# A change to a kernel

A Trainium2 kernel in raw Bass. Each change is traced through the code before it is run; then its result is given, and at the end why.

## The inputs

From the reference program:

~~~python
kernel_name = 'mk_adaln_ffn_d4_seqx_r4_9a1552'
~~~

The reference program's inputs, by name, type and shape:

~~~text
x: float32 [4, 512, 512]
fside_BxSxS_0: float32 [4, 512, 512]
cond_512: float32 [4, 128]
L0_cond_w: float32 [512]
L0_cond_u: float32 [512]
L0_ffn_w_router: float32 [512, 16]
L0_ffn_we1: float32 [16, 512, 256]
L0_ffn_we3: float32 [16, 512, 256]
L0_ffn_we2: float32 [16, 256, 512]
L0_ffn_ws1: float32 [512, 1024]
L0_ffn_ws3: float32 [512, 1024]
L0_ffn_ws2: float32 [1024, 512]
L1_cond_w: float32 [512]
L1_cond_u: float32 [512]
L1_ffn_w_router: float32 [512, 128]
L1_ffn_w_gate: float32 [512, 2048]
L1_ffn_w_up: float32 [512, 2048]
L1_ffn_w_down: float32 [256, 512]
L1_ffn_amplitudes: float32 [128, 8, 2]
L1_ffn_expert_scale: float32 [128]
L1_ffn_shared_w_gate: float32 [512, 512]
L1_ffn_shared_w_up: float32 [512, 512]
L1_ffn_shared_w_down: float32 [512, 512]
L2_cond_w: float32 [512]
L2_cond_u: float32 [512]
L2_ffn_w1: float32 [2048, 512]
L2_ffn_b1: float32 [2048]
L2_ffn_w2: float32 [512, 2048]
L2_ffn_b2: float32 [512]
L3_cond_w: float32 [512]
L3_cond_u: float32 [512]
L3_ffn_w_gate: float32 [2048, 512]
L3_ffn_w_up: float32 [2048, 512]
L3_ffn_w_down: float32 [512, 2048]
~~~

## The kernel

This version passes the check below. Parts that the changes do not touch are left out, as marked.

~~~python
import concourse.bass as bass
from concourse import mybir
F32 = mybir.dt.float32
F32R = mybir.dt.float32r
BF16 = mybir.dt.bfloat16
FP8 = mybir.dt.float8e4
U32 = mybir.dt.uint32
ALU = mybir.AluOpType
ACT = mybir.ActivationFunctionType
AX = mybir.AxisListType
RADD = bass.bass_isa.ReduceOp.add
P = 128
D = 512
C = D // P
NB = 4
S = 512
T = NB * S
Q = S // P
E0, K0 = 16, 4
E1, KB, K1 = 128, 8, 4
HU = 256
# ... lines 22 to 24 left out
BLOCK = 32
MAGIC = 12582912.0
# ... lines 27 to 32 stand in the diff
def alone(engine, passed):
    engine.nop().then_inc(passed, 1)
def adaln_ffn_kernel(nc, A, out):
    place = [16512]
    def sb(name, shape, dt, at=None):
        size = 1
        for k in shape[1:]:
            size *= k
        size *= {F32: 4, F32R: 4, U32: 4, BF16: 2, FP8: 1}[dt]
        size = (size + 31) // 32 * 32
        if at is None:
            at = place[0]
            place[0] += size
        return nc.alloc_sbuf_tensor_at(name, shape, dt, offset=at)
    def sem(name):
        return nc.alloc_semaphore(name)
# ... lines 49 to 54 stand in the diff
    wq_gate = dram("wq_gate", [F, D], BF16)
    wq_up = dram("wq_up", [F, D], BF16)
    wq_down = dram("wq_down", [F, D], BF16)
    wq1 = dram("wq1", [F, D], BF16)
    wq2 = dram("wq2", [F, D], BF16)
    XT = sb("XT", [P, C, T], F32)
    ident = sb("ident", [P, P], F32)
# ... lines 62 to 68 stand in the diff
    wmean = sb("wmean", [P, 2], F32)
    both = place[0]
    Z = [sb("Zh", [P, C, T], F32R), sb("Zl", [P, C, T], F32R)]
    w1_at = place[0] + 2 * 6 * 2 * HU * 4
    W = [[sb(f"W{u}{p}", [P, 6, 2 * HU], F32R) for p in "hl"] for u in range(2)]
# ... lines 74 to 76 left out
    nat = [sb(f"nat{u}", [P, Q, D], F32, at=g_at + u * Q * D * 4) for u in range(2)]
    Ssum = sb("Ssum", [P, 2, T], F32, at=g_at)
# ... lines 79 to 84 left out
    pw = sb("pw", [P, D // BLOCK], F32)
    iv = sb("iv", [P, D // BLOCK], F32)
# ... lines 87 to 104 stand in the diff
        n = 4
        for k in shape[1:]:
            n *= k
        here[0] += (n + 31) // 32 * 32
        return t
    condb = ax("condb", [P, NB * P])
    wv_in = ax("w_in", [P, 4, C])
    uv_in = ax("u_in", [P, 4, C])
    tf = ax("tf", [P, NB])
# ... lines 114 to 119 stand in the diff
    prb = [ax(f"prb{b}", [P, Q, E1 + 4]) for b in range(NB)]
    lg_at = here[0]
    rep = ax("rep", [P, Q, E1 + 4])
    cwt = ax("cwt", [P, Q, P])
    cw0 = ax("cw0", [P, P])
    cwT = ax("cwT", [P, S])
    ckT = ax("ckT", [KB, S])
    here[0] = max(here[0], lg_at + NB * S * 4)
    lgT = [sb(f"lgT{b}", [P, S], F32, at=lg_at + b * S * 4) for b in range(NB)]
    top = ax("top", [P, Q, 8])
    mx = ax("mx", [P, NB, Q])
    sm = ax("sm", [P, Q])
    rs = ax("rs", [P, Q])
    s4 = ax("s4", [P, Q])
    r4 = ax("r4", [P, Q])
    es = ax("es", [P, E1])
    amp = ax("amp", [P, KB, 2])
    mix = ax("mix", [P, KB])
    mixn = ax("mixn", [P, KB])
    mixs = ax("mixs", [P, 2])
# ... lines 140 to 176 left out
    bank = [nc.alloc_psum_tensor(f"bank{i}", [P, 512], F32) for i in range(8)]
    hbk = [[bank[0], bank[1]], [bank[2], bank[3]]]
# ... lines 179 to 181 left out
    s_passed = {e: sem(f"s_passed_{e}") for e in ("dve", "act", "pool", "sp")}
    s_small = sem("s_small")
    s_id = sem("s_id")
    s_tab = sem("s_tab")
# ... lines 186 to 188 left out
    s_fev = sem("s_fev")
    s_xev = sem("s_xev")
    s_fst = [sem("s_fst0"), sem("s_fst1")]
# ... lines 192 to 204 stand in the diff
    s_sgm = sem("s_sgm")
    s_zm = sem("s_zm")
# ... lines 207 to 332 left out
    LAYS = {0: 0, 1: 1, 2: 2, 4: 3, 5: 4, 6: 5}
# ... lines 334 to 359 left out
    def tail_sp(sp):
        sp.wait_ge(s_x, ALLX)
        sp.wait_ge(s_wst, 16 * 80)
        def load_ratio(l, dst, i, done):
            b, q = i // Q, i % Q
            src = ratios[l, b * C:(b + 1) * C, :, q * P:(q + 1) * P].rearrange("c p t -> p c t")
            sp.dma_start(dst[:, :, :], src).then_inc(done, 16)
# ... lines 367 to 374 left out
        for k, (dst, src) in enumerate([(w2T, rows(wq2)), (gT, wq_gate), (uT, wq_up), (dT, rows(wq_down))]):
            sp.dma_start_transpose(dst[:, :, :], src).then_inc(s_wT, 16)
# ... lines 377 to 390 left out
    def tail_dve(v):
        v.wait_ge(s_x, ALLX)
        v.memset(magic[:, :], MAGIC).then_inc(s_mg, 1)
        def body(t, slot, stages):
# ... lines 395 to 404 left out
            def quantise_z():
# ... lines 406 to 412 left out
                v.tensor_scalar(qz[:, :], tq[:, :], MAGIC, 127.0, ALU.subtract, ALU.min).then_inc(s_qz, 1)
# ... lines 414 to 418 left out
            if "B" in stages:
                for k in range(HC):
                    v.wait_ge(s_hp, HC * i + k + 1)
                    hk = hh[:, k * D:(k + 1) * D]
                    v.scalar_tensor_tensor(hk, bh[k % 2][:, :], sb2[:, 4:5], b1b[:, k * D:(k + 1) * D], ALU.mult, ALU.add).then_inc(s_hv, 1)
# ... lines 424 to 431 left out
                v.reciprocal(stB[:, 12:13], stB[:, 5:6]).then_inc(s_hs, 1)
                own_b(v.tensor_scalar(stB[:, 7:8], stB[:, 5:6], wmean[:, 1:2], None, ALU.mult))
            for k in range(HC):
# ... lines 435 to 440 left out
                if "C" in stages and k == 0:
# ... lines 442 to 450 left out
                    v.reciprocal(bz[3][:, :], bz[2][:, :]).then_inc(s_bz, 1)
                if "E" in stages and k == 0:
                    v.wait_ge(s_op3, e + 1)
                    v.tensor_tensor(tile_x(e), chan(bo), tile_x(e), ALU.add).then_inc(s_yo, 1)
# ... lines 455 to 458 left out
                if "B" in stages and k < 2:
# ... lines 460 to 462 left out
                    v.tensor_scalar(qh[:, part], hh[:, part], MAGIC, 127.0, ALU.subtract, ALU.min).then_inc(s_qh, 1)
# ... lines 464 to 467 left out
            if "D" in stages:
# ... lines 469 to 474 left out
                v.reciprocal(bi[3][:, :], bi[2][:, :]).then_inc(s_m3, 1)
# ... lines 476 to 490 left out
            if "B" in stages:
                v.wait_ge(s_op2, i + 1)
                v.scalar_tensor_tensor(tile_x(i), chan(bo), stB[:, 7:8], tile_x(i), ALU.mult, ALU.add).then_inc(s_x2, 1)
        passes(v, body)
    def tail_act(act):
# ... lines 496 to 498 left out
        def begin(n):
# ... lines 500 to 503 left out
            for c4 in range(C):
                last = act.activation(xcol[:, c4, :], XT[:, c4, bass.ds(n * P, P)], ACT.Identity, bias=b2c[:, c4:c4 + 1])
            last.then_inc(s_xc, 1)
        def body(t, slot, stages):
# ... lines 508 to 510 left out
            if "A" in stages:
# ... lines 512 to 515 left out
                act.activation(tile_x(a), chan(bx), ACT.Copy).then_inc(s_xk, 1)
# ... lines 517 to 523 left out
            for k in range(HC):
# ... lines 525 to 528 left out
                if "E" in stages and k in (0, 2):
                    u = k // 2
                    act.wait_ge(s_t8, 2 * e + u + 1)
                    act.activation(ibT[:, u * HT:(u + 1) * HT, :].rearrange("p c t -> p (c t)"), bf(bq), ACT.Copy).then_inc(s_e8, 1)
            if "D" in stages:
                act.activation(warm[:, 1:2], magic[:, 0:1], ACT.Silu)
            for k in range(HC):
# ... lines 536 to 539 left out
                if "B" in stages and k < 2:
                    part = slice(k * HH, (k + 1) * HH)
                    act.wait_ge(s_hs, i + 1)
                    act.activation(hh[:, part], hh[:, part], ACT.Identity, bias=magic[:, 0:1], scale=stB[:, 12:13]).then_inc(s_ht, 1)
            if "A" in stages:
                act.wait_ge(s_t3, a + 1)
                act.activation(qzT[:, :, :].rearrange("p c t -> p (c t)"), bf(bq)[:, 0:D], ACT.Copy).then_inc(s_e3, 1)
            if "C" in stages:
                act.wait_ge(s_t6, c + 1)
                act.activation(mzT[:, :, :].rearrange("p c t -> p (c t)"), bf(bz_t)[:, 0:D], ACT.Copy).then_inc(s_e6, 1)
            if "B" in stages:
                for u in range(2):
                    act.wait_ge(s_t4, 2 * i + u + 1)
                    act.activation(qhT[:, u * HT:(u + 1) * HT, :].rearrange("p c t -> p (c t)"), bf((bq, bz_t)[u]), ACT.Copy).then_inc(s_e4, 1)
            act.activation(warm[:, 0:1], magic[:, 0:1], ACT.Sigmoid)
        passes(act, body)
    def tail_pool(g):
        g.wait_ge(s_x, ALLX)
        half = slice(NI // 2, NI)
        def ratio_mult(n, slot):
            g.wait_ge(s_sg2, n + 1)
            g.wait_ge(s_r2[slot], 8 * (n - slot) + 16)
            g.tensor_tensor(z2T[:, :, :], z2T[:, :, :], r2[slot][:, :, :], ALU.mult).then_inc(s_z2, 1)
# ... lines 563 to 584 left out
    def tail_pe(pe):
# ... lines 586 to 590 left out
        def body(t, slot, stages):
# ... lines 592 to 599 left out
            for k in range(HC):
# ... lines 601 to 615 left out
                if "C" in stages and k == 1:
# ... lines 617 to 620 left out
                    pe.wait_ge(s_r3[1 - slot], 8 * (c - (1 - slot)) + 16)
                    turn(lambda n: r3[1 - slot][:, n, :], C, bx, ident, s_t5)
            if "E" in stages:
                pe.wait_ge(s_wT, 16 * 5)
                pe.wait_ge(s_x2, min(t, NT) if isinstance(t, int) else t)
# ... lines 626 to 668 left out
    def _(sp):
        vec = lambda name: A[name].rearrange("(c p) -> p c", p=P)
        with nc.allow_non_contiguous_dma("channel tables, once"):
            sp.dma_start(condb[:, :], A["cond_512"].rearrange("(o b) k -> o (b k)", o=1).to_broadcast([P, NB * P])).then_inc(s_small, 16)
# ... lines 673 to 675 left out
        def portion(parts, r, q, slot):
            at_least(sp, s_wlo, q - 1)
            if not isinstance(q, int):
                alone(sp, s_passed["sp"])
            for where, src in parts[r]:
                dst = raw[slot][:, where:where + 1, :] if isinstance(where, int) else raw[slot][:, :, where]
                sp.dma_start(dst, src).then_inc(s_raw[slot], 16)
# ... lines 683 to 687 left out
        def load_batch(b):
            for kind in range(2):
                at_least(sp, s_tr, 8 * (b - 1) + 4 * (kind + 1))
                sp.dma_start(nat[kind][:, :, :], src_of[kind][b].rearrange("(q p) d -> p q d", p=P)).then_inc(s_nat[kind], 16)
        load_batch(0)
        unit(shared0_pool(0), 0, 0, 2)
        load_batch(1)
# ... lines 695 to 701 stand in the diff
                portion(w_parts(shared0_pool(0)), 2, 2, 0)
        for u in range(1, 3):
# ... lines 704 to 711 stand in the diff
            pick = lambda w: w[bass.ds(e, 1)].rearrange("o d h -> (o d) h")
            return (pick(A["L0_ffn_we1"]), pick(A["L0_ffn_we3"]), pick(A["L0_ffn_we2"]))
        def store_cw(b):
            sp.wait_ge(s_rev[2], b + 1)
            for q in range(Q):
                sp.dma_start(cw_rows[:, b * S + q * P:b * S + (q + 1) * P], cwT[32 * q:32 * q + E0, 0:P]).then_inc(s_cst, 16)
# ... lines 718 to 726 left out
        def along(j, s8):
            first = sum(len(ALONG[s]) for s in range(s8))
            for k, (kind, name, a) in enumerate(ALONG[s8]):
# ... lines 730 to 732 left out
                alone(sp, s_passed["sp"])
                at_least(sp, s_ab, N_AB * j + idx - n_mx)
                alone(sp, s_passed["sp"])
                sp.dma_start(wt[:, :], w_rows[name].rearrange("(i p) f -> i p f", p=P)[bass.ds(2 * j + a, 1)].rearrange("o p f -> (o p) f")).then_inc(s_wt, 16)
                if kind == "mx":
                    sp.wait_ge(s_wq, N_MX * j + n_mx + 1)
                    alone(sp, s_passed["sp"])
                    sp.dma_start(w_to[name].rearrange("(i p) f -> i p f", p=P)[bass.ds(2 * j + a, 1)].rearrange("o p f -> (o p) f"), wo[:, :]).then_inc(s_wst, 16)
        def cw_load(rows, row, tt, n, slot):
            sp.wait_ge(s_g, 2 * n - 2 * CW_SLOTS + 2)
            alone(sp, s_passed["sp"])
            src = rows[bass.ds(row, 1), tt * S:(tt + 1) * S].to_broadcast([P, S])
            sp.dma_start(cwb[slot][:, :], src).then_inc(s_cwb[slot], 16)
        def ahead_cw(rows, n0, j, s8, last):
            m8 = s8 + 1
            if m8 < 8 or not last:
                cw_load(rows, 2 * (j + m8 // 8) + m8 % 8 // 4, m8 % 4, n0 + 8 * j + m8, m8 % CW_SLOTS)
        portion(w_parts(expert_pool(1)), 0, 15, 1)
        cw_load(cw_rows, 0, 0, 16, 0)
        def expert_pair(j, last):
# ... lines 753 to 760 stand in the diff
                    portion(w_parts(pool), tt, 15 + 6 * nj + 3 * par + tt, (15 + 3 * par + tt) % 2)
                ahead_cw(cw_rows, 16, j, s8, last)
                if s8 - 1 in LAYS:
                    k = LAYS[s8 - 1]
                    sp.wait_ge(s_rat, NB * C + 6 * j + k + 1)
                    sp.dma_start(ratios[k % 3, bass.ds(2 * j + k // 3, 1)].rearrange("o p f -> (o p) f"), ro[k % 2][:, :]).then_inc(s_rst[k % 2], 16)
                along(j, s8)
        expert_pair(0, False)
        with sp.Fori(1, E0 // 2 - 1) as j:
            expert_pair(j, False)
        expert_pair(E0 // 2 - 1, True)
        sp.wait_ge(s_rst[0], 16 * 24)
        sp.wait_ge(s_rst[1], 16 * 24)
        def load_ratios1(lo, hi):
            for i in range(lo, hi):
                if i >= 2:
                    sp.wait_ge(s_zm, NB * C + i - 1)
                sp.dma_start(ro[i % 2][:, :], ratios[0, i]).then_inc(s_rld[i % 2], 16)
# ... lines 779 to 787 left out
        sp.wait_ge(s_kt[0], 16 * 8)
        sp.dma_start(rw_raw[:, :, :], A["L1_ffn_w_router"].rearrange("(c p) e -> p c e", p=P)).then_inc(s_rwl, 16)
        sp.dma_start(es[:, :], A["L1_ffn_expert_scale"].rearrange("(o e) -> o e", o=1).to_broadcast([P, E1])).then_inc(s_rwl, 16)
# ... lines 791 to 801 left out
        def base_pair(j, last, name, first):
            for s8 in range(8):
                ahead_cw(ck_rows, NK, j, s8, last)
                nj, npar, ntt = j + (s8 + 1) // 8, (s8 + 1) % 8 // 4, (s8 + 1) % 4
                if ntt < 2 and not (last and s8 in (3, 4, 7)):
                    q = PQK + 4 * nj + 2 * npar + 2 + ntt
                    portion(w_parts(base_pool(2 * nj + npar + 1)), ntt, q, ntt % 2)
                elif last and s8 == 4:
# ... lines 810 to 813 left out
                view = lambda w: w.rearrange("(i p) f -> i p f", p=P)[bass.ds(8 * (j - first) + s8, 1)].rearrange("o p f -> (o p) f")
                sp.wait_ge(s_wq, 48 + 8 * j + s8)
                alone(sp, s_passed["sp"])
                sp.dma_start(wt[:, :], view(w_rows[name])).then_inc(s_wt, 16)
                sp.wait_ge(s_wq, 48 + 8 * j + s8 + 1)
                alone(sp, s_passed["sp"])
# ... lines 820 to 823 left out
        sp.wait_ge(s_wst, 16 * (48 + 8 * (HALF_PAIRS + 1)))
        sp.dma_start_transpose(w1T[:, :, :], wq1).then_inc(s_wT, 16)
# ... lines 826 to 856 stand in the diff
        v.tensor_reduce(tf[:, :], condb[:, :].rearrange("p (b k) -> p b k", k=P), AX.X, ALU.add).then_inc(s_tab, 1)
        v.wait_ge(s_taba, 3)
        v.tensor_scalar(hb_[:, :], tf[:, :], 0.5, 0.5, ALU.mult, ALU.add).then_inc(s_tab, 1)
        v.tensor_scalar(cb4[:, :], tf[:, :], 0.2, 0.8, ALU.mult, ALU.add).then_inc(s_tab, 1)
        v.wait_ge(s_tab, 3)
# ... lines 862 to 894 stand in the diff
            if ready is not None:
                v.wait_ge(s_scw, ready)
                v.tensor_tensor(sg[m][:, :], sg[m][:, :], hbk[m][1][:, :], ALU.mult).then_inc(s_g, 1)
            else:
                v.wait_ge(s_silu, 2 * n + m + 1)
                v.scalar_tensor_tensor(sg[m][:, :], sg[m][:, :], scale, hbk[m][1][:, :], ALU.mult, ALU.mult).then_inc(s_g, 1)
        def add_out(n, tt):
            for d in range(C):
                v.wait_ge(s_o, 4 * n + d + 1)
                xt = XT[:, d, tt * S:(tt + 1) * S]
                v.tensor_tensor(xt, xt, obk[d][:, :], ALU.add).then_inc(s_x, 1)
        def step(n, tt, scale, cnt=None, out=True):
            for m in range(2):
                gate(n, m, scale, None if cnt is None else 2 * cnt + m + 1)
            if out:
                add_out(n - 1, (tt - 1) % 4)
        def shared_units(u0, nu, scale, first, more=None):
            for u in range(nu):
                for tt in range(4):
                    step(4 * (u0 + u) + tt, tt, scale, out=not (first and u == 0 and tt == 0))
# ... lines 915 to 921 left out
        def router(layer, E):
# ... lines 923 to 932 left out
            v.tensor_tensor(RW[1][:, :, 0:E], rw_raw[:, :, 0:E], RW[0][:, :, 0:E].bitcast(F32), ALU.subtract).then_inc(s_rw, 1)
# ... lines 934 to 940 left out
            for b in range(NB):
# ... lines 942 to 945 left out
                v.tensor_tensor(prb[b][:, :, 0:E], lg, mx[:, b, :].rearrange("p (q o) -> p q o", o=1).to_broadcast([P, Q, E]), ALU.subtract).then_inc(s_lgs, 1)
                mine(v.memset(prb[b][:, :, E:E + 4], -5.0))
        def choose(layer, E, b):
# ... lines 949 to 964 left out
            mine(v.tensor_reduce(s4[:, :], cw, AX.X, ALU.add))
            if layer:
                mine(v.tensor_scalar(s4[:, :], s4[:, :], 1e-8, None, ALU.add))
            mine(v.reciprocal(r4[:, :], s4[:, :]))
            if layer:
                mine(v.tensor_tensor(cw, cw, wide(r4), ALU.mult))
                v.tensor_tensor(cw, cw, es[:, :].rearrange("p (o e) -> p o e", o=1).to_broadcast([P, Q, E]), ALU.mult).then_inc(s_cwd, 1)
# ... lines 972 to 975 left out
        sh = 1.0 / (K0 + 1.0)
        shared_units(0, 2, sh, True)
# ... lines 978 to 985 stand in the diff
            def own(ins):
                k[0] += 1
# ... lines 988 to 990 left out
            wide = lambda t: t[:, :].rearrange("p (n o) -> p n o", o=1).to_broadcast([P, D // BLOCK, BLOCK])
# ... lines 992 to 994 left out
            own(v.reciprocal(iv[:, :], sc[:, :]))
# ... lines 996 to 999 left out
            own(v.tensor_tensor(wv[:, :], wv[:, :], wt[:, :], ALU.add))
            own(v.tensor_tensor(wv[:, :], wv[:, :], wt[:, :], ALU.subtract))
            at_least(v, s_wst, 16 * mxn)
            v.tensor_tensor(blocks(wo), blocks(wv), wide(sc), ALU.mult).then_inc(s_wq, 1)
        def expert_pair(j):
            for s8 in range(8):
# ... lines 1006 to 1008 left out
                gate(n, 0, None, 2 * cnt + 1)
# ... lines 1010 to 1027 stand in the diff
                    if kind == "mx":
                        n_mx = sum(x[0] == "mx" for x in ALONG_FLAT[:first + k])
                        mx_tile(10 * j + first + k, N_MX * j + n_mx)
        expert_pair(0)
        with v.Fori(1, E0 // 2) as j:
# ... lines 1033 to 1035 left out
        v.tensor_reduce(absall[:, :], abssum[:, :, :], AX.X, ALU.add).then_inc(s_ws, 1)
# ... lines 1037 to 1039 left out
        v.reciprocal(wscale[:, :], wmean[:, :]).then_inc(s_ws, 1)
        v.wait_ge(s_ws, 3)
        def z_batch(b):
            for i in range(b * C, (b + 1) * C):
                v.wait_ge(s_rld[i % 2], 16 * (i // 2 + 1))
                v.wait_ge(s_zs, i + 1)
                z = zs[i % C][:, :]
                v.tensor_tensor(z, z, ro[i % 2][:, :], ALU.mult).then_inc(s_zm, 1)
# ... lines 1048 to 1055 left out
        def base_pair(j, which):
            for s8 in range(8):
# ... lines 1058 to 1060 left out
                for m in range(2):
# ... lines 1062 to 1064 left out
                    v.tensor_tensor(st, st, sg[m][:, :], ALU.add).then_inc(s_sadd, 1)
                v.wait_ge(s_wt, 16 * (80 + 8 * j + s8 + 1))
                base = MXD * 48 + 2 * (8 * j + s8)
                v.tensor_scalar(wt[:, :], wt[:, :], wscale[:, which:which + 1], 1.0, ALU.mult, ALU.min).then_inc(s_wd, 1)
                v.wait_ge(s_wd, base + 1)
                v.tensor_scalar(wt[:, :], wt[:, :], -1.0, MAGIC, ALU.max, ALU.add).then_inc(s_wd, 1)
                v.wait_ge(s_wd, base + 2)
                v.wait_ge(s_wst, 16 * (48 + 8 * j + s8))
                v.tensor_scalar(wo[:, :], wt[:, :], MAGIC, None, ALU.subtract).then_inc(s_wq, 1)
# ... lines 1074 to 1077 left out
        for tt in range(4):
            for d in range(C):
                v.wait_ge(s_o, 4 * (NOUT + tt) + d + 1)
                xt = XT[:, d, tt * S:(tt + 1) * S]
                v.tensor_tensor(xt, xt, obk[d][:, :], ALU.add).then_inc(s_x, 1)
        tail_dve(v)
    @block.scalar
    def _(a):
        a.wait_ge(s_tab, 1)
        a.wait_ge(s_small, 16 * 9)
        a.activation(tf[:, :], tf[:, :], ACT.Sigmoid).then_inc(s_taba, 1)
# ... lines 1089 to 1095 stand in the diff
                at_least(a, sem_, val)
            a.activation(W[par][0][:, rows:rows + 2, :], raw[slot][:, :, :], ACT.Copy).then_inc(s_whi, 1)
        def z_hi(zi, par, dst):
            a.wait_ge(s_zm, zi + 1)
            a.activation(dst, sg[par][:, :], ACT.Copy).then_inc(s_zh, 1)
        def zt(t, c, b):
            return t[:, c, bass.ds(b * S, S)]
        def begin(b, c):
            i = C * b + c
# ... lines 1105 to 1123 stand in the diff
                    a.wait_ge(s_z, i - 1)
                a.wait_ge(s_xev, i + 1)
                alone(a, s_passed["act"])
                a.activation(sg[c % 2][:, :], zt(XT, c, b), ACT.Sigmoid).then_inc(s_sgm, 1)
                if not (isinstance(i, int) and i == 0):
# ... lines 1129 to 1133 left out
            split_hi(r, 0, r, 0, 2 * r, [])
        with a.Fori(1, NB - 1) as b:
# ... lines 1136 to 1141 stand in the diff
            a.wait_ge(s_h, 2 * n + m + 1)
            at_least(a, *sg_free)
            a.activation(sg[m][:, :], hbk[m][0][:, :], ACT.Silu).then_inc(s_silu, 1)
            if g_par is not None:
                a.wait_ge(s_g, 2 * n + m + 1)
                at_least(a, s_o, 4 * n - 4)
                a.activation(G[g_par][0][:, m, :], sg[m][:, :], ACT.Copy).then_inc(s_gh, 1)
        def portion(U, par, r, q, half_, free_n=None):
            free = [(s_h, 8 * (U - 1))] if r < 2 else [(s_o, 16 * (U - 1))]
            split_hi(q, half_, (q if isinstance(q, int) else free_n) % 2, par, 2 * r, free)
# ... lines 1152 to 1154 left out
        def router(layer, E):
# ... lines 1156 to 1158 left out
            for b in range(NB):
                a.wait_ge(s_rp[0], NB * layer + b + 1)
                a.activation(lgT[b][:, :], hbk[b // 2][b % 2][:, :], ACT.Copy).then_inc(s_rev[0], 1)
            for b in range(NB):
                a.wait_ge(s_lgs, NB * layer + b + 1)
                a.activation(prb[b][:, :, 0:E], prb[b][:, :, 0:E], ACT.Exp).then_inc(s_pex, 1)
        def chosen_out(layer, b):
            a.wait_ge(s_rp[2], NB * layer + b + 1)
            if layer:
                a.activation(cwT[:, :], obk[3][:, :], ACT.Copy).then_inc(s_rev[2], 1)
            else:
                at_least(a, s_cst, 16 * Q * b)
                a.activation(cwT[:, 0:P], obk[3][:, 0:P], ACT.Copy).then_inc(s_rev[2], 1)
        def mixed_out(b):
# ... lines 1173 to 1175 left out
            a.activation(ckT[:, :], obk[2 if b < NB - 1 else 1][0:KB, :], ACT.Copy).then_inc(s_rev[3], 1)
# ... lines 1177 to 1193 left out
                        else:
                            portion(u + 1, (u + 1) % 2, tt, q, q // 2)
# ... lines 1196 to 1218 stand in the diff
                        a.wait_ge(s_wt, 16 * (10 * j + first + k + 1))
                        col = abssum[:, 0 if name == "w1" else 1, bass.ds(2 * j + t, 1)]
                        alone(a, s_passed["act"])
                        a.activation(wt[:, :], wt[:, :], ACT.Abs, accum_out=col).then_inc(s_ab, 1)
        expert_pair(0)
        with a.Fori(1, E0 // 2) as j:
            expert_pair(j)
        def z_batch(b):
            a.wait_ge(s_x, 4 * (N0 - NB + b + 1))
            for c in range(C):
# ... lines 1229 to 1235 stand in the diff
                a.wait_ge(s_zm, NB * C + b * C + c + 1)
                a.activation(zt(Z[0], c, b), zs[c][:, :], ACT.Copy).then_inc(s_zh, 1)
# ... lines 1238 to 1244 left out
        def base_pair(j, last):
            for s8 in range(8):
                par, tt = s8 // 4, s8 % 4
                n = NK + 8 * j + s8
                for m in range(2):
                    cnt = 2 * (8 * j + s8) + m + 1 - 2
                    free = (s_sadd, cnt) if not (isinstance(cnt, int) and cnt <= 0) else (s_gl, 2 * NOUT)
                    if not isinstance(cnt, int) and s8 == 0:
                        a.wait_ge(s_gl, 2 * NOUT)
                    half(n, m, free)
                if tt < 2 and not (last and par == 1):
# ... lines 1256 to 1263 left out
        for tt in range(4):
# ... lines 1265 to 1268 left out
            a.activation(W[1][0][:, 2 * (tt % 2):2 * (tt % 2) + 2, :], Ssum[:, :, tt * S:(tt + 1) * S], ACT.Copy).then_inc(s_sh, 1)
        tail_act(a)
    @block.gpsimd
    def _(g):
        g.memset(ident[:, :], 0.0).then_inc(s_id, 1)
        g.memset(identb[:, :], 0.0).then_inc(s_id, 1)
        g.wait_ge(s_id, 2)
# ... lines 1276 to 1292 stand in the diff
        def zt(t, c, b):
            return t[:, c, bass.ds(b * S, S)]
# ... lines 1295 to 1304 stand in the diff
        def split_lo(q, slot, par, rows):
# ... lines 1306 to 1312 stand in the diff
        with g.Fori(1, NB - 1) as b:
            setup_batch(b, False)
# ... lines 1315 to 1317 left out
        def lo(n, m, par):
            g.wait_ge(s_gh, 2 * n + m + 1)
            g.tensor_tensor(G[par][1][:, m, :], sg[m][:, :], G[par][0][:, m, :].bitcast(F32), ALU.subtract).then_inc(s_gl, 1)
        def weigh(n, m, slot, half_):
            g.wait_ge(s_silu, 2 * n + m + 1)
            g.wait_ge(s_cwb[slot], 16 * (half_ + 1))
            g.tensor_tensor(sg[m][:, :], sg[m][:, :], cwb[slot][:, :], ALU.mult).then_inc(s_scw, 1)
# ... lines 1325 to 1335 left out
        def expert_pair(j):
            for s8 in range(8):
                par, tt = s8 // 4, s8 % 4
# ... lines 1339 to 1353 stand in the diff
        g.wait_ge(s_ws, 1)
        g.partition_all_reduce(absall[:, :], absall[:, :], P, RADD).then_inc(s_wsg, 1)
        def z_batch(b):
            for c in range(C):
                g.wait_ge(s_zh, NB * C + b * C + c + 1)
                g.tensor_tensor(zt(Z[1], c, b), zs[c][:, :], zt(Z[0], c, b).bitcast(F32), ALU.subtract).then_inc(s_z, 1)
# ... lines 1360 to 1362 left out
        def base_pair(j, last):
            for s8 in range(8):
# ... lines 1365 to 1368 left out
                if tt < 2 and not (last and par == 1):
# ... lines 1370 to 1376 left out
        for tt in range(4):
            g.wait_ge(s_sh, tt + 1)
            r = 2 * (tt % 2)
            g.tensor_tensor(W[1][1][:, r:r + 2, :], Ssum[:, :, tt * S:(tt + 1) * S],
                            W[1][0][:, r:r + 2, :].bitcast(F32), ALU.subtract).then_inc(s_sl, 1)
# ... lines 1382 to 1384 left out
    def _(pe):
        pe.wait_ge(s_id, 4)
        def setup_batch(b):
            for kind in range(2):
                pe.wait_ge(s_nat[kind], 16 * (b + 1))
                for c in range(C):
                    at_least(pe, (s_fev, s_xev)[kind], 4 * (b - 1) + c + 1 if isinstance(b, int) else 4 * b - 3 + c)
                    dst = (hbk[c // 2][c % 2], obk[c])[kind]
# ... lines 1393 to 1398 left out
        def hidden(n, par, tt, q=None, z=None):
# ... lines 1400 to 1404 left out
            for m in range(2):
                at_least(pe, s_g, 2 * n + m - 1)
                for k in range(2):
                    last = None
                    for c in range(C):
                        for w, act in PASSES:
                            last = pe.matmul(hbk[m][k][:, :], W[par][w][:, c, k * HU + m * P:k * HU + (m + 1) * P],
                                             Z[act][:, c, tt * S:(tt + 1) * S], start=(c == 0 and (w, act) == PASSES[0]),
                                             stop=(c == C - 1 and (w, act) == PASSES[-1]))
                last.then_inc(s_h, 1)
# ... lines 1415 to 1462 left out
        def mix_chosen(b, dst):
            pe.wait_ge(s_rev[2], NB + b + 1)
            pe.wait_ge(s_mix, 1)
            pe.matmul(dst[0:KB, :], mixn[:, :], cwT[:, :], start=True, stop=True).then_inc(s_rp[3], 1)
# ... lines 1467 to 1475 left out
        pe.wait_ge(s_fev, NB * C)
# ... lines 1477 to 1530 left out
~~~

## The check

Each version is built for the chip and then run in the instruction-level simulator with its race detector on. The run must end, and the outputs must be finite and agree with the reference within bounds. A version can fail by a data race, a semaphore race, a deadlock, NaN or inf, wrong values, a read of memory that it has not written, or a refusal by the build. The simulator fills memory that was never written with NaN and refuses most reads of bytes that still belong to an earlier tile.

## Change 1, to the kernel above

~~~diff
--- before.py
+++ after.py
@@ -27,6 +27,7 @@
 EXPONENT = 0x7F800000
 TINY = 2.0 ** -120
 CW_SLOTS = 2
+E30 = 10686474581524.463
 def at_least(engine, sem, value):
     if not (isinstance(value, int) and value <= 0):
         engine.wait_ge(sem, value)
@@ -49,6 +50,8 @@
     def dram(name, shape, dt):
         return nc.dram_tensor(name, shape, dt).ap()
     ft = dram("ft", [C * NB, P, S], F32)
+    fek = dram("fek", [C * NB, P, S], F32)
+    fekv = dram("fekv", [C * NB, P, S], F32)
     ratios = dram("ratios", [3, C * NB, P, S], F32)
     cw_rows = dram("cw_rows", [E0, T], F32)
     ck_rows = dram("ck_rows", [KB, T], F32)
@@ -62,7 +65,8 @@
     identb = sb("identb", [P, P], BF16)
     dec = sb("dec", [P, 4, NB * C], F32)
     ub = sb("ub", [P, 4, NB * C], F32)
-    ncb = sb("ncb", [P, NB * C], F32)
+    nncb = sb("nncb", [P, NB * C], F32)
+    dcs = sb("dcs", [P, 4, NB * C], F32)
     abssum = sb("abssum", [P, 2, NB * C], F32)
     absall = sb("absall", [P, 2], F32)
     wscale = sb("wscale", [P, 2], F32)
@@ -87,18 +91,19 @@
     sc = sb("sc", [P, D // BLOCK], F32)
     aux = place[0]
     kt = [sb(f"kt{u}", [P, S], F32) for u in range(2)]
-    uk = sb("uk", [P, S], F32)
+    an = sb("an", [P, S], F32)
     ek = sb("ek", [P, S], F32)
     ekv = sb("ekv", [P, S], F32)
     euk = sb("euk", [P, S], F32)
-    eukv = sb("eukv", [P, S], F32)
+    num = sb("num", [P, S], F32)
     nf = sb("nf", [P, S], F32)
     df = sb("df", [P, S], F32)
-    back = sb("back", [P, S + 8], F32)
+    ad = sb("ad", [P, S], F32)
     ro = [sb(f"ro{u}", [P, S], F32) for u in range(2)]
     eks = [ek, sb("ek2", [P, S], F32, at=w1_at)]
     ekvs = [ekv, sb("ekv2", [P, S], F32, at=w1_at + S * 4)]
-    zs = [uk, ek, ekv, euk]
+    inv0 = sb("inv0", [P, S], F32, at=w1_at + 2 * S * 4)
+    zs = [an, ek, ekv, euk]
     here = [aux]
     def ax(name, shape, dt=F32):
         t = sb(name, shape, dt, at=here[0])
@@ -114,6 +119,7 @@
     hb_ = ax("hb_", [P, NB])
     cb4 = ax("cb4", [P, NB])
     ew = ax("ew", [P, 4, C])
+    dpl = ax("dpl", [P, 4, NB * C])
     here[0] = aux
     rw_raw = ax("rw_raw", [P, C, P])
     RW = [ax("RWh", [P, C, P], F32R), ax("RWl", [P, C, P], F32R)]
@@ -192,13 +198,19 @@
     s_kt = [sem("s_kt0"), sem("s_kt1")]
     s_kc = sem("s_kc")
     s_ek = sem("s_ek")
-    s_ekv = sem("s_ekv")
-    s_uk = sem("s_uk")
     s_euk = sem("s_euk")
-    s_gm = sem("s_gm")
-    s_lay = sem("s_lay")
-    s_nd = sem("s_nd")
-    s_dd = sem("s_dd")
+    s_kek = sem("s_kek")
+    s_fw = sem("s_fw")
+    s_sc = sem("s_sc")
+    s_bw = sem("s_bw")
+    s_diag = sem("s_diag")
+    s_num = sem("s_num")
+    s_dsum = sem("s_dsum")
+    s_den = sem("s_den")
+    s_lninv = sem("s_lninv")
+    s_inv0 = sem("s_inv0")
+    s_prod = sem("s_prod")
+    s_inv = sem("s_inv")
     s_rat = sem("s_rat")
     s_rst = [sem("s_rst0"), sem("s_rst1")]
     s_rld = [sem("s_rld0"), sem("s_rld1")]
@@ -695,7 +707,10 @@
         for b in range(NB):
             for i in range(C * b, C * (b + 1)):
                 sp.wait_ge(s_fev, i + 1)
+                sp.wait_ge(s_kc, i + 1)
                 sp.dma_start(ft[i], kt[i % 2][:, :]).then_inc(s_fst[i % 2], 16)
+                sp.dma_start(fek[i], eks[i % 2][:, :]).then_inc(s_fst[i % 2], 16)
+                sp.dma_start(fekv[i], ekvs[i % 2][:, :]).then_inc(s_fst[i % 2], 16)
             if b + 2 < NB:
                 load_batch(b + 2)
             if b == 1:
@@ -704,8 +719,8 @@
             unit(shared0_pool(u), 3 * u, u % 2)
         sp.wait_ge(s_rat, NB * C)
         sp.wait_ge(s_z, NB * C)
-        sp.wait_ge(s_fst[0], 16 * 8)
-        sp.wait_ge(s_fst[1], 16 * 8)
+        sp.wait_ge(s_fst[0], 48 * 8)
+        sp.wait_ge(s_fst[1], 48 * 8)
         sp.dma_start(rw_raw[:, :, 0:E0], A["L0_ffn_w_router"].rearrange("(c p) e -> p c e", p=P)).then_inc(s_rwl, 16)
         unit(shared0_pool(3), 9, 1, 2)
         def expert_pool(e):
@@ -753,8 +768,13 @@
             for s8 in range(8):
                 if s8 in (0, 4):
                     a = s8 // 4
-                    at_least(sp, s_gm, 13 + 6 * j + 3 * a)
-                    sp.dma_start(kt[a][:, :], ft[bass.ds(2 * j + a, 1)].rearrange("o p f -> (o p) f")).then_inc(s_kt[a], 16)
+                    row = lambda t: t[bass.ds(2 * j + a, 1)].rearrange("o p f -> (o p) f")
+                    at_least(sp, s_diag, 13 + 6 * j + 3 * a)
+                    sp.dma_start(kt[a][:, :], row(ft)).then_inc(s_kt[a], 16)
+                    at_least(sp, s_fw, 32 + 12 * j + 6 * a)
+                    alone(sp, s_passed["sp"])
+                    sp.dma_start(ek[:, :], row(fek)).then_inc(s_kek, 16)
+                    sp.dma_start(ekv[:, :], row(fekv)).then_inc(s_kek, 16)
                 nj, par, tt = j + (s8 + 1) // 8, (s8 + 1) % 8 // 4, (s8 + 1) % 4
                 if tt < 3 and not (last and s8 == 7):
                     pool = shared1_pool(0) if last and par == 1 else expert_pool(2 * nj + par + 1)
@@ -826,31 +846,36 @@
         sp.dma_start(b1b[:, :], A["L2_ffn_b1"].rearrange("(o f) -> o f", o=1).to_broadcast([P, F])).then_inc(s_tb, 16)
         base_pair(HALF_PAIRS + 1, True, "w2", HALF_PAIRS)
         tail_sp(sp)
-    def lay_dve(v, s, p, l, i, buf, ek, ekv):
-        one = lambda t: t[:, l, bass.ds(i, 1)]
-        v.wait_ge(s_ek, p + 1)
-        at_least(v, s_euk, s)
-        v.tensor_scalar(uk[:, :], buf[:, :], one(ub), 30.0, ALU.add, ALU.min).then_inc(s_uk, 1)
-        v.wait_ge(s_ekv, p + 1)
-        at_least(v, s_nd, 2 * s)
-        keep = one(dec).to_broadcast([P, S])
-        v.tensor_tensor_scan(nf[:, :], keep, ekv[:, :], 0.0, ALU.mult, ALU.add)
-        v.tensor_tensor_scan(back[:, S - 1::-1], keep, ekv[:, S - 1::-1], 0.0, ALU.mult, ALU.add).then_inc(s_lay, 1)
-        v.wait_ge(s_lay, 4 * s + 1)
-        v.scalar_tensor_tensor(nf[:, :], back[:, 1:S + 1], one(dec), nf[:, :], ALU.mult, ALU.add).then_inc(s_lay, 1)
-        v.tensor_tensor_scan(df[:, :], keep, ek[:, :], 0.0, ALU.mult, ALU.add)
-        v.wait_ge(s_lay, 4 * s + 2)
-        v.tensor_tensor_scan(back[:, S - 1::-1], keep, ek[:, S - 1::-1], 0.0, ALU.mult, ALU.add).then_inc(s_lay, 1)
-        v.wait_ge(s_lay, 4 * s + 3)
-        v.scalar_tensor_tensor(df[:, :], back[:, 1:S + 1], one(dec), df[:, :], ALU.mult, ALU.add).then_inc(s_lay, 1)
-    def ratio_dve(v, s, i, dst):
-        v.wait_ge(s_nd, 2 * s + 2)
+    def lay_forward(v, l, i, ek, ekv, which):
+        keep = dec[:, l, bass.ds(i, 1)].to_broadcast([P, S])
+        if which == 0:
+            v.tensor_tensor_scan(nf[:, :], keep, ekv[:, :], 0.0, ALU.mult, ALU.add).then_inc(s_fw, 1)
+        else:
+            v.tensor_tensor_scan(df[:, :], keep, ek[:, :], 0.0, ALU.mult, ALU.add).then_inc(s_fw, 1)
+    def lay_diagonal(v, s, buf):
         v.wait_ge(s_euk, s + 1)
-        v.tensor_scalar(euk[:, :], euk[:, :], 1e-8, None, ALU.max).then_inc(s_dd, 1)
-        v.wait_ge(s_dd, 2 * s + 1)
-        v.reciprocal(uk[:, :], euk[:, :]).then_inc(s_dd, 1)
-        v.wait_ge(s_dd, 2 * s + 2)
-        v.scalar_tensor_tensor(dst, eukv[:, :], ncb[:, bass.ds(i, 1)], uk[:, :], ALU.mult, ALU.mult).then_inc(s_rat, 1)
+        v.scalar_tensor_tensor(num[:, :], euk[:, :], E30, buf[:, :], ALU.min, ALU.mult).then_inc(s_diag, 1)
+    def lay_backward(v, s, l, i, which):
+        keep = dec[:, l, bass.ds(i, 1)].to_broadcast([P, S - 1])
+        v.wait_ge(s_sc, 2 * s + which + 1)
+        t, scaled = ((nf, an), (df, ad))[which]
+        v.tensor_tensor_scan(t[:, S - 2::-1], keep, scaled[:, S - 2::-1], t[:, S - 1:S], ALU.mult, ALU.add).then_inc(s_bw, 1)
+    def lay_sums(v, s):
+        v.wait_ge(s_bw, 2 * s + 1)
+        v.wait_ge(s_diag, s + 1)
+        v.tensor_tensor(num[:, :], nf[:, :], num[:, :], ALU.add).then_inc(s_num, 1)
+        v.wait_ge(s_bw, 2 * s + 2)
+        v.scalar_tensor_tensor(euk[:, :], euk[:, :], E30, df[:, :], ALU.min, ALU.add).then_inc(s_dsum, 1)
+        v.wait_ge(s_dsum, s + 1)
+        v.tensor_scalar(euk[:, :], euk[:, :], 1e-8, None, ALU.max).then_inc(s_den, 1)
+    def ratio_dve(v, s, i, inv, dst):
+        v.wait_ge(s_inv0, s + 1)
+        v.tensor_tensor(euk[:, :], euk[:, :], inv[:, :], ALU.mult).then_inc(s_prod, 1)
+        v.wait_ge(s_prod, s + 1)
+        v.scalar_tensor_tensor(inv[:, :], euk[:, :], 2.0, inv[:, :], ALU.subtract, ALU.mult).then_inc(s_inv, 1)
+        v.wait_ge(s_inv, s + 1)
+        v.wait_ge(s_num, s + 1)
+        v.scalar_tensor_tensor(dst, num[:, :], nncb[:, bass.ds(i, 1)], inv[:, :], ALU.mult, ALU.mult).then_inc(s_rat, 1)
     @block.vector
     def _(v):
         v.wait_ge(s_small, 16 * 9)
@@ -862,33 +887,43 @@
         for b in range(NB):
             v.tensor_scalar(dec[:, :, b * C:(b + 1) * C], ew[:, :, :], hb_[:, b:b + 1], None, ALU.mult)
             v.tensor_copy(ub[:, :, b * C:(b + 1) * C], uv_in[:, :, :])
-            v.tensor_copy(ncb[:, b * C:(b + 1) * C], cb4[:, b:b + 1].to_broadcast([P, C])).then_inc(s_tab, 1)
+            v.tensor_scalar(nncb[:, b * C:(b + 1) * C], cb4[:, b:b + 1].to_broadcast([P, C]), -1.0, None, ALU.mult).then_inc(s_tab, 1)
         v.wait_ge(s_tab, 3 + NB)
-        v.memset(back[:, S:S + 8], 0.0).then_inc(s_tab, 1)
+        v.tensor_scalar(dcs[:, :, :], dec[:, :, :], -1.0, 1.0, ALU.mult, ALU.add)
+        v.tensor_scalar(dpl[:, :, :], dec[:, :, :], 1.0, None, ALU.add).then_inc(s_tab, 1)
         v.wait_ge(s_tab, 4 + NB)
+        v.tensor_tensor(dcs[:, :, :], dcs[:, :, :], dpl[:, :, :], ALU.mult).then_inc(s_tab, 1)
+        v.wait_ge(s_tab, 5 + NB)
         def z_mul(zi, par, src):
             v.wait_ge(s_sgm, zi + 1)
             v.tensor_tensor(sg[par][:, :], sg[par][:, :], src, ALU.mult).then_inc(s_zm, 1)
         def clamp(i, slot):
-            v.wait_ge(s_fev, i + 1)
-            v.tensor_scalar(eks[slot][:, :], kt[slot][:, :], 30.0, None, ALU.min).then_inc(s_kc, 1)
+            v.wait_ge(s_ek, i + 1)
+            v.scalar_tensor_tensor(ekvs[slot][:, :], eks[slot][:, :], E30, kt[slot][:, :], ALU.min, ALU.mult)
+            v.tensor_scalar(eks[slot][:, :], eks[slot][:, :], E30, None, ALU.min).then_inc(s_kc, 1)
         def setup_batch(b, last):
             for c in range(C):
                 i = C * b + c
+                v.wait_ge(s_kc, i + 1)
+                lay_forward(v, 0, i, eks[c % 2], ekvs[c % 2], 0)
+                lay_forward(v, 0, i, eks[c % 2], ekvs[c % 2], 1)
+                if not (isinstance(i, int) and i == 0):
+                    ratio_dve(v, i - 1, i - 1, inv0, ro[(c + 1) % 2][:, :])
+                    v.wait_ge(s_rat, i)
+                    z_mul(i - 1, (c + 1) % 2, ro[(c + 1) % 2][:, :])
+                lay_diagonal(v, i, kt[c % 2])
+                lay_backward(v, i, 0, i, 0)
                 if not (last and c == C - 1):
                     clamp(i + 1, (c + 1) % 2)
-                if not (isinstance(i, int) and i == 0):
-                    ratio_dve(v, i - 1, i - 1, ro[(c + 1) % 2][:, :])
-                    v.wait_ge(s_rat, i)
-                    z_mul(i - 1, (c + 1) % 2, ro[(c + 1) % 2][:, :])
-                lay_dve(v, i, i, 0, i, kt[c % 2], eks[c % 2], ekvs[c % 2])
+                lay_backward(v, i, 0, i, 1)
+                lay_sums(v, i)
         clamp(0, 0)
         setup_batch(0, False)
         with v.Fori(1, NB - 1) as b:
             setup_batch(b, False)
         setup_batch(NB - 1, True)
         n = NB * C
-        ratio_dve(v, n - 1, n - 1, ro[1][:, :])
+        ratio_dve(v, n - 1, n - 1, inv0, ro[1][:, :])
         v.wait_ge(s_rat, n)
         z_mul(n - 1, 1, ro[1][:, :])
         def gate(n, m, scale, ready):
@@ -978,8 +1013,6 @@
         router(0, E0)
         shared_units(2, 2, sh, False, lambda k: choose(0, E0, k) if k < NB else None)
         v.wait_ge(s_cst, 16 * NB * Q)
-        v.memset(back[:, S:S + 8], 0.0).then_inc(s_tab, 1)
-        v.wait_ge(s_tab, 5 + NB)
         def mx_tile(w, mxn):
             v.wait_ge(s_wt, 16 * (w + 1))
             k = [0]
@@ -1010,18 +1043,20 @@
                 if s8 - 1 in LAYS:
                     k = LAYS[s8 - 1]
                     at_least(v, s_rst[k % 2], 16 * (3 * j + k // 2))
-                    ratio_dve(v, 16 + 6 * j + k, 2 * j + k // 3, ro[k % 2][:, :])
-                if s8 in (0, 4):
-                    a = s8 // 4
-                    v.wait_ge(s_kt[a], 16 * (j + 1))
-                    v.wait_ge(s_rat, 16 + 6 * j + 3 * a)
-                    v.tensor_scalar(uk[:, :], kt[a][:, :], 30.0, None, ALU.min).then_inc(s_kc, 1)
+                    ratio_dve(v, 16 + 6 * j + k, 2 * j + k // 3, ad, ro[k % 2][:, :])
                 gate(n, 1, None, 2 * cnt + 2)
                 if s8 in LAYS:
                     k = LAYS[s8]
-                    if k % 3:
-                        v.wait_ge(s_rat, 16 + 6 * j + k)
-                    lay_dve(v, 16 + 6 * j + k, 16 + 2 * j + k // 3, 1 + k % 3, 2 * j + k // 3, kt[k // 3], ek, ekv)
+                    s, l, i = 16 + 6 * j + k, 1 + k % 3, 2 * j + k // 3
+                    v.wait_ge(s_kt[k // 3], 16 * (j + 1))
+                    v.wait_ge(s_kek, 32 * i + 32)
+                    v.wait_ge(s_rat, s)
+                    lay_forward(v, l, i, ek, ekv, 0)
+                    lay_forward(v, l, i, ek, ekv, 1)
+                    lay_diagonal(v, s, kt[k // 3])
+                    lay_backward(v, s, l, i, 0)
+                    lay_backward(v, s, l, i, 1)
+                    lay_sums(v, s)
                 add_out(n - 1, (tt - 1) % 4)
                 first = sum(len(ALONG[s]) for s in range(s8))
                 for k, (kind, _name, _a) in enumerate(ALONG[s8]):
@@ -1089,7 +1124,7 @@
         a.activation(ew[:, :, :], wv_in[:, :, :], ACT.Exp).then_inc(s_taba, 1)
         a.wait_ge(s_taba, 2)
         a.activation(ew[:, :, :], ew[:, :, :], ACT.Exp, scale=-1.0).then_inc(s_taba, 1)
-        a.wait_ge(s_tab, 4 + NB)
+        a.wait_ge(s_tab, 5 + NB)
         def split_hi(q, half, slot, par, rows, free):
             a.wait_ge(s_raw[slot], 32 * (half + 1))
             for sem_, val in free:
@@ -1105,19 +1140,33 @@
             a.wait_ge(s_tr, 8 * b + c + 1)
             at_least(a, s_fst[c % 2], 16 * (2 * b + c // 2))
             if not (isinstance(i, int) and i < 2):
-                a.wait_ge(s_gm, i - 1)
+                a.wait_ge(s_diag, i - 1)
+            a.activation(eks[c % 2][:, :], hbk[c // 2][c % 2][:, :], ACT.Exp).then_inc(s_ek, 1)
             a.activation(kt[c % 2][:, :], hbk[c // 2][c % 2][:, :], ACT.Copy).then_inc(s_fev, 1)
-            a.wait_ge(s_kc, i + 1)
-            a.activation(eks[c % 2][:, :], eks[c % 2][:, :], ACT.Exp).then_inc(s_ek, 1)
+        def scale(s, l, i, which):
+            a.wait_ge(s_fw, 2 * s + which + 1)
+            a.activation((an, ad)[which][:, :], (nf, df)[which][:, :], ACT.Copy, scale=dcs[:, l, bass.ds(i, 1)]).then_inc(s_sc, 1)
+        def diagonal(s, l, i, buf):
+            at_least(a, s_inv, s)
+            a.activation(euk[:, :], buf[:, :], ACT.Exp, bias=ub[:, l, bass.ds(i, 1)]).then_inc(s_euk, 1)
+        def guess(s, inv):
+            a.wait_ge(s_den, s + 1)
+            a.activation(inv[:, :], euk[:, :], ACT.Ln).then_inc(s_lninv, 1)
+            a.wait_ge(s_lninv, s + 1)
+            a.activation(inv[:, :], inv[:, :], ACT.Exp, scale=-1.0).then_inc(s_inv0, 1)
         def setup_batch(b, last):
             for c in range(C):
                 i = C * b + c
+                if not (isinstance(i, int) and i == 0):
+                    guess(i - 1, inv0)
+                scale(i, 0, i, 0)
+                scale(i, 0, i, 1)
+                a.wait_ge(s_fev, i + 1)
+                diagonal(i, 0, i, kt[c % 2])
                 if c < C - 1:
                     begin(b, c + 1)
                 elif not last:
                     begin(b + 1, 0)
-                a.wait_ge(s_uk, i + 1)
-                a.activation(euk[:, :], uk[:, :], ACT.Exp).then_inc(s_euk, 1)
                 a.wait_ge(s_tr, 8 * b + 4 + c + 1)
                 a.activation(zt(XT, c, b), obk[c][:, :], ACT.Copy).then_inc(s_xev, 1)
                 if not (isinstance(i, int) and i < 2):
@@ -1136,6 +1185,7 @@
             setup_batch(b, False)
         split_hi(2, 1, 0, 0, 4, [])
         setup_batch(NB - 1, True)
+        guess(NB * C - 1, inv0)
         z_hi(NB * C - 1, 1, zt(Z[0], C - 1, NB - 1))
         a.wait_ge(s_z, NB * C)
         def half(n, m, sg_free, g_par=None):
@@ -1196,23 +1246,23 @@
         shared_units(0, 2)
         router(0, E0)
         shared_units(2, 2, lambda k: more_out(0, k))
-        def lay_act(s):
-            a.wait_ge(s_uk, s + 1)
-            a.activation(euk[:, :], uk[:, :], ACT.Exp).then_inc(s_euk, 1)
         def expert_pair(j):
             for s8 in range(8):
                 par, tt = s8 // 4, s8 % 4
                 n = 16 + 8 * j + s8
                 half(n, 0, (s_gl, 2 * n - 1), s8 % 2)
-                if s8 in (0, 4):
-                    a.wait_ge(s_kc, 16 + 2 * j + s8 // 4 + 1)
-                    a.activation(ek[:, :], uk[:, :], ACT.Exp).then_inc(s_ek, 1)
                 half(n, 1, (s_gl, 2 * n), s8 % 2)
                 if tt < 3:
                     loc = 15 + 3 * par + tt
                     portion(5 + 2 * j + par, (5 + par) % 2, tt, 6 * j + loc, 3 * j + loc // 2, loc)
                 if s8 in LAYS:
-                    lay_act(16 + 6 * j + LAYS[s8])
+                    k = LAYS[s8]
+                    s, l, i = 16 + 6 * j + k, 1 + k % 3, 2 * j + k // 3
+                    a.wait_ge(s_kt[k // 3], 16 * (j + 1))
+                    diagonal(s, l, i, kt[k // 3])
+                    scale(s, l, i, 0)
+                    scale(s, l, i, 1)
+                    guess(s, ad)
                 first = sum(len(ALONG[s]) for s in range(s8))
                 for k, (kind, name, t) in enumerate(ALONG[s8]):
                     if kind == "abs":
@@ -1229,7 +1279,6 @@
                 i = b * C + c
                 if b == 0:
                     a.wait_ge(s_rat, NB * C + 6 * E0 // 2)
-                    a.wait_ge(s_nd, 2 * (NB * C + 6 * E0 // 2))
                 at_least(a, s_z, NB * C + i - 3 if b else 0)
                 a.activation(zs[c][:, :], zt(XT, c, b), ACT.Sigmoid).then_inc(s_zs, 1)
             for c in range(C):
@@ -1276,17 +1325,6 @@
         for t in (ident, identb):
             g.affine_select(out=t[:, :], in_=t[:, :], compare_op=ALU.not_equal, fill=1.0, base=0,
                             pattern=[[-1, P]], channel_multiplier=1).then_inc(s_id, 1)
-        def ekv_of(p, buf, ek, ekv):
-            g.wait_ge(s_ek, p + 1)
-            g.tensor_tensor(ekv[:, :], ek[:, :], buf[:, :], ALU.mult).then_inc(s_ekv, 1)
-        def lay(s, buf):
-            g.wait_ge(s_euk, s + 1)
-            g.tensor_tensor(eukv[:, :], euk[:, :], buf[:, :], ALU.mult).then_inc(s_gm, 1)
-            g.wait_ge(s_lay, 4 * s + 2)
-            g.wait_ge(s_gm, s + 1)
-            g.tensor_tensor(eukv[:, :], nf[:, :], eukv[:, :], ALU.add).then_inc(s_nd, 1)
-            g.wait_ge(s_lay, 4 * s + 4)
-            g.tensor_tensor(euk[:, :], df[:, :], euk[:, :], ALU.add).then_inc(s_nd, 1)
         def z_lo(zi, par, dst, hi):
             g.wait_ge(s_zh, zi + 1)
             g.tensor_tensor(dst, sg[par][:, :], hi, ALU.subtract).then_inc(s_z, 1)
@@ -1295,10 +1333,6 @@
         def setup_batch(b, last):
             for c in range(C):
                 i = C * b + c
-                lay(i, kt[c % 2])
-                if not (last and c == C - 1):
-                    n = (c + 1) % 2
-                    ekv_of(i + 1, kt[n], eks[n], ekvs[n])
                 if not (isinstance(i, int) and i == 0):
                     cz, bz_ = ((c - 1), b) if c else (C - 1, b - 1)
                     z_lo(i - 1, (c + 1) % 2, zt(Z[1], cz, bz_), zt(Z[0], cz, bz_).bitcast(F32))
@@ -1306,7 +1340,6 @@
             g.wait_ge(s_whi, q + 1)
             g.tensor_tensor(W[par][1][:, rows:rows + 2, :], raw[slot][:, :, :],
                             W[par][0][:, rows:rows + 2, :].bitcast(F32), ALU.subtract).then_inc(s_wlo, 1)
-        ekv_of(0, kt[0], eks[0], ekvs[0])
         setup_batch(0, False)
         for r in range(2):
             split_lo(r, r, 0, 2 * r)
@@ -1339,15 +1372,11 @@
                 n = 16 + 8 * j + s8
                 weigh(n, 0, s8 % 2, 4 * j + s8 // 2)
                 lo(n, 0, s8 % 2)
-                if s8 in (0, 4):
-                    ekv_of(16 + 2 * j + s8 // 4, kt[s8 // 4], ek, ekv)
                 weigh(n, 1, s8 % 2, 4 * j + s8 // 2)
                 lo(n, 1, s8 % 2)
                 if tt < 3:
                     loc = 15 + 3 * par + tt
                     split_lo(6 * j + loc, loc % 2, (5 + par) % 2, 2 * tt)
-                if s8 in LAYS:
-                    lay(16 + 6 * j + LAYS[s8], kt[LAYS[s8] // 3])
         expert_pair(0)
         with g.Fori(1, E0 // 2) as j:
             expert_pair(j)
~~~

### Trace

1. Hunks in order.
 - Constant `E30`, the exp(30) cap.
 - DRAM `fek`, `fekv`. `nncb` replaces `ncb`; `dcs` is new.
 - `an`, `num`, `ad` replace `uk`, `eukv`, `back`; `inv0` is placed at `w1_at + 2*S*4`; `zs[0]` becomes `an`; `dpl` is new.
 - Semaphores: `s_ekv`, `s_uk`, `s_gm`, `s_lay`, `s_nd`, `s_dd` go; twelve arrive (`s_kek`, `s_fw`, ...).
 - SP: three stores per `i` on `s_fst[i % 2]`; final waits become `48 * 8`; the expert pair reloads `ek`, `ekv`.
 - DVE: `lay_dve` is split into forward, diagonal, backward and sums; `ratio_dve` becomes one Newton step.
 - DVE tables: `nncb`, `dcs`, `dpl`. `clamp` waits on `s_ek`, reads `kt` and `eks`, writes `ekvs` and `eks`.
 - DVE `setup_batch` and `expert_pair` are reordered.
 - ACT: `begin` takes Exp and Copy from PSUM; `scale`, `diagonal`, `guess` are new.
 - Pool: `ekv_of` and `lay` go.

2. Tables. The DVE increments `s_tab` to 3, then NB times to 7, `dpl` to 8, the `dcs` product to 9. ACT waits `5 + NB` = 9 and the DVE waits 8, then 9. The product waits for 8 before reading `dpl` and `dcs`. `dec` reads are behind the wait for 7. The value is (1-d)(1+d) = 1-d². This closes at `v.wait_ge(s_tab, 5 + NB)`. The removed second memset of `back` took its own increment and wait with it, and no printed wait on `s_tab` exceeds 9.

3. Algebra. The forward scan gives F[t] = d·F[t-1] + x[t]. The backward scan is B[t] = d·B[t+1] + (1-d²)·F[t], starting from B[S-1] = F[S-1]. For an impulse at s, the tail t ≥ s gives d^(t-s)·[(1-d²)(1 + d² + ...) + the final power] = d^(t-s), and t < s gives d^(s-t). That is the two-sided decay with the centre counted once. The old form is forward + d·back[t+1], the same sum. In Newton, euk·inv gives p, and (p-2)·inv = -(2-p)·inv; the sign is cancelled by `nncb` = -cb4. The sums agree.

4. Startup order for i = 0. The body of `begin(0, 0)` is:
 `a.activation(eks[c % 2][:, :], hbk..., ACT.Exp).then_inc(s_ek, 1)`
 `a.activation(kt[c % 2][:, :], hbk..., ACT.Copy).then_inc(s_fev, 1)`
 So `s_ek` = 1 when the Exp completes, while `kt[0]` is written by the next instruction and announced only by `s_fev` = 1.

5. The DVE side for i = 0. After `v.wait_ge(s_tab, 9)` comes `clamp(0, 0)`:
 `v.wait_ge(s_ek, i + 1)` with i = 0 waits for 1.
 `v.scalar_tensor_tensor(ekvs[slot]..., eks[slot]..., E30, kt[slot]..., ALU.min, ALU.mult)` reads `eks[0]` and `kt[0]`.
 Question: does anything order the read of `kt[0]` after the Copy? The old clamp waited `s_fev`; that line is removed. The only waits in front are on tables and `s_ek`. The ACT queue is in order, so `s_ek` = 1 says the Exp is done and says nothing of the Copy behind it. The Copy is ACT's work of the following several hundred nanoseconds, just as the DVE is released. The read of `kt[0]` and the write of `kt[0]` are therefore unordered. The Trainium skill's architecture page calls unsynchronised concurrent access by independent engines a real hazard. This does not close.

6. A middle trip, i = 1. `begin(0, 1)` follows `diagonal(0, ...)` on ACT. The DVE calls `clamp(1, 1)` after `lay_backward(v, 0, 0, 0, 0)`, whose wait is `s_sc` ≥ 1. ACT issues `scale` before `begin(0, 1)`, so that wait gives no edge from the Copy into `kt[1]`. `lay_diagonal` waits `s_euk` = 1, and `diagonal(0)` also precedes `begin(0, 1)`. The same race exists for i = 1. For the last trip, i = 15, `clamp(15, 1)` waits `s_ek` ≥ 16, and the Copy carries `s_fev` = 16, which the DVE does not wait for. The fault is in every trip.

7. Is the later reader of `kt` safe? ACT does `a.wait_ge(s_fev, i + 1)` and then `diagonal`, which increments `s_euk`; `lay_diagonal` waits `s_euk`. That read of `kt` is ordered. Only `clamp`'s read is exposed.

8. The `s_fst` counts. SP issues three stores for i = 0, each `.then_inc(s_fst[0], 16)`, a total of 48. ACT's unchanged `at_least(a, s_fst[c % 2], 16 * (2 * b + c // 2))` for b = 0, c = 2 waits for 16 before writing `eks[0]` and `kt[0]`. Three DMAs are in flight on one semaphore, and the Trainium skill's DMA page says early engine completions of another DMA can fill the count and that completion is not FIFO per issuing engine. So 16 does not mean that any one of them has read its source. `s_diag` ≥ 1 orders only the DVE's reads. The Exp into `eks[0]` can overwrite the source of `fek[0]` still being stored; the next `clamp` does the same to `ekvs[0]`. The final waits were raised to `48 * 8`, this one was not. It is a second fault, at i = 2, which can be seen as a race on the data or as an ambiguous wait.

9. Store order on SP. `sp.wait_ge(s_kc, i + 1)` covers the second clamp instruction, and `ekvs` is written by the one before it in the DVE's FIFO. Both stores are issued after `s_kc`. The `s_fev` wait covers `kt`. This holds for i = 0.

10. Deadlock in setup. For i = 0: `clamp` needs `s_ek`; the forward scans need `s_kc` = 1; ACT's `scale` needs `s_fw` = 1 and 2; `diagonal` has no `s_inv` wait at s = 0; `lay_diagonal` needs `s_euk` = 1; `lay_backward` needs `s_sc` = 1, then 2; the sums raise `s_den` = 1; `guess(0)` runs at the head of ACT's i = 1 trip. The DVE's `ratio_dve(0)` at i = 1 needs `s_inv0` = 1, which that guess supplies. For `scale(1)`, `nf` comes from the DVE forwards placed before `ratio_dve`. `begin(0, 2)` needs `s_diag` ≥ 1, already given. No cycle appears.

11. The expert part. `s_fw` counts two per layer: after 16 setup trips it is 32, and each reload waits 32 + 12j + 6a, so six forwards have read `ek` and `ekv` before the overwrite. `s_kek` ≥ 32·i + 32 covers both loads and no third load is in flight. `s_diag` 13 + 6j + 3a equals 16 + 6j + 3a - 3, so for a = 0 the slot's previous use (the first three layers of the earlier pair) is done. `guess(s, ad)` writes `ad` after `s_den`, which the DVE raises after `lay_sums` waits both `s_bw`, so the backward read of `ad` is finished. These close.

12. Weighing. Step 5 is met first: it is `clamp(0, 0)`, the first scan-related DVE instruction, unordered on every schedule. Step 8 comes at i = 2. The accesses to the `kt[0]` bytes themselves have no ordering edge, which is what the race detector looks for. The forecast is a data race on `kt[0]` between ACT's Copy and the DVE's `scalar_tensor_tensor` in `clamp`.

Verdict before the run: it fails with a data race (chance of passing: 3 in 100).

### Result

The version failed with a data race.

~~~text
RaceCondition: Single-core race (core 0)
READ(kt0_86) without proper synchronization with prior op WRITE(kt0_86) which is Activation instruction #5, but this READ is only synchronized with Activation instructions through #4.
Prior Instruction I-5759 : ACT Activation out=[dt.float32@kt0_86_set:[[512, 128], [1, 512]]] in=[dt.float32@bank0_set:[[512, 128], [1, 512]], 0, 1, 0] func=ActivationFunctionType.Copy  update:S[s_fev]++1
Current Instruction I-1624 : DVE TensorScalarPtr wait:S[s_ek]>=1 out=[dt.float32@ekv_90_set:[[512, 128], [1, 512]]] in=[dt.float32@ek_89_set:[[512, 128], [1, 512]], 10686474581524.463, dt.float32@kt0_86_set:[[512, 128], [1, 512]]] op0=AluOpType.min reverse0=False op1=AluOpType.mult reverse1=False apply_transpose=False is_tensor_scalar_addr=False is_scalar_tensor_tensor=True is_tensor_tensor_scan=False negate_second_output=False 
~~~

## Why change 1 failed

Another version passed the same check. Against the failing version (the hunks that bear on the fault; 7 others are left out):

~~~diff
--- before.py
+++ after.py
@@ -898,6 +901,7 @@
             v.wait_ge(s_sgm, zi + 1)
             v.tensor_tensor(sg[par][:, :], sg[par][:, :], src, ALU.mult).then_inc(s_zm, 1)
         def clamp(i, slot):
+            v.wait_ge(s_fev, i + 1)
             v.wait_ge(s_ek, i + 1)
             v.scalar_tensor_tensor(ekvs[slot][:, :], eks[slot][:, :], E30, kt[slot][:, :], ALU.min, ALU.mult)
             v.tensor_scalar(eks[slot][:, :], eks[slot][:, :], E30, None, ALU.min).then_inc(s_kc, 1)
@@ -1138,17 +1144,18 @@
         def begin(b, c):
             i = C * b + c
             a.wait_ge(s_tr, 8 * b + c + 1)
-            at_least(a, s_fst[c % 2], 16 * (2 * b + c // 2))
+            at_least(a, s_fst[c % 2], 48 * (2 * b + c // 2))
             if not (isinstance(i, int) and i < 2):
                 a.wait_ge(s_diag, i - 1)
             a.activation(eks[c % 2][:, :], hbk[c // 2][c % 2][:, :], ACT.Exp).then_inc(s_ek, 1)
             a.activation(kt[c % 2][:, :], hbk[c // 2][c % 2][:, :], ACT.Copy).then_inc(s_fev, 1)
         def scale(s, l, i, which):
             a.wait_ge(s_fw, 2 * s + which + 1)
+            alone(a, s_passed["act"])
             a.activation((an, ad)[which][:, :], (nf, df)[which][:, :], ACT.Copy, scale=dcs[:, l, bass.ds(i, 1)]).then_inc(s_sc, 1)
-        def diagonal(s, l, i, buf):
-            at_least(a, s_inv, s)
-            a.activation(euk[:, :], buf[:, :], ACT.Exp, bias=ub[:, l, bass.ds(i, 1)]).then_inc(s_euk, 1)
+        def diagonal(s):
+            a.wait_ge(s_uk, s + 1)
+            a.activation(euk[:, :], num[:, :], ACT.Exp).then_inc(s_euk, 1)
         def guess(s, inv):
             a.wait_ge(s_den, s + 1)
             a.activation(inv[:, :], euk[:, :], ACT.Ln).then_inc(s_lninv, 1)
~~~

The message names the pair: ACT's Copy writing `kt0`, with `update:S[s_fev]++1`, and the DVE's `scalar_tensor_tensor` in `clamp(0, 0)`, with `wait:S[s_ek]>=1`. In `begin`, ACT issues the Exp into `eks` with `.then_inc(s_ek, 1)`, then the Copy into `kt` with `.then_inc(s_fev, 1)`. The Exp is the fourth activation in the printed ACT code, after the Sigmoid on `tf` and two Exps on `ew`; the Copy is the fifth. So `s_ek` = 1 covers ACT through #4, and the read of `kt[0]` needs #5. The change removed `v.wait_ge(s_fev, i + 1)` from `clamp`, although the new clamp reads `kt` as its second tensor.

The rule comes from the message: a read must be synchronised with the instruction that wrote the bytes. An increment on an earlier instruction of the same queue does not do that.

The repair puts `v.wait_ge(s_fev, i + 1)` back in front of the `s_ek` wait. That is a real edge to the Copy and cures the fault.

A chip could be harmed too: the engines run independently, and the Trainium skill's architecture page calls unsynchronised access to the same memory a real hazard. The DVE could multiply by old bytes of `kt` (not run).

The trace in hindsight. The forecast was right. Step 5 decided it: `clamp` waits only on `s_ek`, and the Copy signals `s_fev`. Step 4 gave the issue order that the message confirms as #4 and #5. Step 11 names only the earlier pair as the slot's previous use. At j = 0 the value 13 does not reach the setup use of `kt[0]` at i = 14, but `sp.wait_ge(s_rat, NB * C)` does. The call that starts `begin(0, 0)` stands in left-out lines.

Step 8's second fault is a threshold of 16 where three stores add 48. The passing version does not have it: the line reads `48 * (2 * b + c // 2)`. The run stopped earlier, so that fault and the deadlock reasoning of step 10 are untested by this result.

To carry over. When a change makes an instruction read a second buffer, check that its wait counts the semaphore of the instruction that writes that buffer, or of a later compute instruction on the same engine, not of one issued just before the writer. When more DMAs are added to a semaphore, recompute every wait on it, not only the final ones.
